# A change to a kernel

A Trainium2 kernel in Tile for eight cores. Each change is traced through the code before it is run; then its result is given, and at the end why.

## The inputs

From the reference program:

~~~python
kernel_name = 'mk_seq_postln_d1_jaxref_r8_ff2d49'
_drawn_inputs = setup_float32
def setup_float32(seed: int=0):
    np.random.seed(seed)
    _w = jnp.asarray
    def _L0_attn_setup():
        import jax, jax.numpy as jnp
        import numpy as np
        B, S, D = (2, 256, 256)
        H, G = (16, 4)
        HD = D // H
        KV = HD * G
        key = jax.random.key(0)
        ks = jax.random.split(key, 5)
        scale = 1.0 / np.sqrt(D)
        return {'x': jax.random.normal(ks[0], (B, S, D), dtype=jnp.float32), 'Wqkv': jax.random.normal(ks[1], (D, D + 2 * KV), dtype=jnp.float32) * scale, 'bqkv': jax.random.normal(ks[2], (D + 2 * KV,), dtype=jnp.float32) * 0.01, 'Wout': jax.random.normal(ks[3], (D, D), dtype=jnp.float32) * scale, 'bout': jax.random.normal(ks[4], (D,), dtype=jnp.float32) * 0.01}
    _L0_attn_in = _L0_attn_setup()
    def _L0_ffn_setup():
        import jax, jax.numpy as jnp
        import numpy as np
        GROUP_SIZE = 64
        def ternary_quant(w_fp32, g=GROUP_SIZE):
            w = w_fp32.astype(jnp.bfloat16)
            w_g = w.reshape(-1, g)
            scale = jnp.clip(jnp.mean(jnp.abs(w_g), axis=-1, keepdims=True), 1e-08, None)
            q = jnp.clip(jnp.round(w_g / scale), -1, 1)
            w_hat = (q * scale).reshape(w.shape)
            return w + jax.lax.stop_gradient(w_hat - w)
        def rms_norm(x):
            eps = jnp.finfo(x.dtype).eps.astype(jnp.float32)
            xf = x.astype(jnp.float32)
            inv = jax.lax.rsqrt(jnp.mean(xf * xf, axis=-1, keepdims=True) + eps)
            return (xf * inv).astype(x.dtype)
        key = jax.random.key(0)
        k1, k2, k3 = jax.random.split(key, 3)
        B, S, D = (2, 256, 256)
        H = 4 * D
        x = jax.random.normal(k1, (B, S, D), dtype=jnp.float32).astype(jnp.bfloat16)
        w_gate_up = jax.random.normal(k2, (2 * H, D), dtype=jnp.float32) * 0.02
        w_proj = jax.random.normal(k3, (D, H), dtype=jnp.float32) * 0.02
        return {'x': x, 'w_gate_up': w_gate_up, 'w_proj': w_proj}
    _L0_ffn_in = _L0_ffn_setup()
    _d = {'L0_attn_x': _L0_attn_in['x'], 'L0_attn_Wqkv': _L0_attn_in['Wqkv'], 'L0_attn_bqkv': _L0_attn_in['bqkv'], 'L0_attn_Wout': _L0_attn_in['Wout'], 'L0_attn_bout': _L0_attn_in['bout'], 'L0_ffn_w_gate_up': _L0_ffn_in['w_gate_up'], 'L0_ffn_w_proj': _L0_ffn_in['w_proj']}
    _x0 = _d['L0_attn_x']
    _d['L0_attn_x'] = jax.random.normal(jax.random.fold_in(jax.random.key(0), 1), (16, 256, 256), dtype=_x0.dtype)
    del _x0
    return _d
def setup_float32(seed=0):
    import zlib
    import numpy as np
    out = dict(_drawn_inputs(seed))
    spreads = {}
    factors = {'L0_attn_bqkv': 5.485, 'L0_attn_bout': 5.462}
    for name, (base, spread) in spreads.items():
        noise = np.random.default_rng([zlib.crc32(name.encode()), seed]).standard_normal(out[name].shape)
        drawn = base * np.exp(spread * noise) if base else spread * noise
        out[name] = jnp.asarray(drawn.astype(out[name].dtype))
    for name, factor in factors.items():
        out[name] = (out[name] * factor).astype(out[name].dtype)
    return out
def setup_inputs():
    return {k: jnp.asarray(v).astype(jnp.bfloat16) for k, v in setup_float32(0).items()}
~~~

## The kernel

This version passes the check below.

~~~python
from contextlib import ExitStack
from concourse import mybir, bass
from concourse.libnrt import ArmIdentity
from concourse.kernels.custom_comms.operand import get_peer_info
ALL = ("core_a", "core_b", "hbm")
BF = mybir.dt.bfloat16
F32 = mybir.dt.float32
ACT = mybir.ActivationFunctionType
ALU = mybir.AluOpType
AX = mybir.AxisListType
ET = mybir.EngineType
MAGIC = 12582912.0
ORDER = """
ident mset wkp wqp1 D D D D D D D D trx0 xe0 trx1 xe1 D D K0 wqp0 V1 bq bps Ve1 Q0 qsA bcol Ke0 Qe00 K1 Q1
Qe10 Qe01 D S0 Qe11 trx3 xe3 E0 S2 E2 trx2 qmA qrA Ke1 V0 D D S7 E7 xe2 Q2 S4 E4 Ve0 qzA wTA weA wsA V2 S1 E1
Qe20 Qe21 Q3 Qe30 Qe31 K3 S3 E3 S5 Ke3 PV00 K2 qsB S6 Ke2 PV01 E5 Ve2 E6 qmB N0 V3 S9 E9 PV10 qrB A0 S11 E11
Ae0 PV11 Ve3 N1 B0 L0 S8 E8 D A1 Ae1 S15 B1 E15 qzB wTB S10 S12 Lp0 Ln0 C0 PV20 E10 PV21 Ce0 E12 weB S13 E13
G00 L1 Lp1 Ln1 C1 wsB S14 E14 N2 A2 Ae2 Ce1 G03 a03 B2 L2 PV30 PV31 G10 N3 G02 m03 A3 Ae3 a00 Lp2 Ln2 C2 v00
m00 Ce2 q00 G01 a01 B3 L3 Lp3 m01 a02 q03 m02 Ln3 v10 G11 a11 q02 G21 a10 m10 G20 v20 q01 v11 a20 G23 a23 v23
m23 Y0 R0 i0 ip0 a21 C3 Ce3 m21 G22 a22 v22 m22 q23 q21 G30 z0 m20 m11 q11 G31 Y1 a30 m30 q30 q10 R1 i1 a31
m31 q31 zp0 o0 q20 q22 Y2 ip1 R2 i2 ip2 Y3 R3 z1 i3 ip3 zp1 z2 zp2 z3 o2 zp3 o3 o1 sd1 sd3 sd2 sd0
""".split()
ENG = dict(
Ae0="DVE", Ae1="DVE", Ae2="DVE", Ae3="DVE", Ce0="ACT", Ce1="DVE", Ce2="DVE", Ce3="DVE", Ke0="ACT", Ke1="DVE",
Ke2="DVE", Ke3="DVE", Ln0="DVE", Ln1="DVE", Ln2="ACT", Ln3="DVE", Qe00="DVE", Qe01="ACT", Qe10="DVE",
Qe11="DVE", Qe20="DVE", Qe21="DVE", Qe30="DVE", Qe31="DVE", Ve0="DVE", Ve1="ACT", Ve2="DVE", Ve3="DVE",
bcol="DVE", bq="DVE", m00="Pool", m10="DVE", m11="DVE", m20="DVE", m22="Pool", m23="DVE", o0="ACT", o1="ACT",
o2="DVE", o3="DVE", q00="ACT", q01="Pool", q02="Pool", q03="Pool", q10="ACT", q11="DVE", q20="ACT", q21="DVE",
q22="ACT", q23="ACT", q30="DVE", q31="DVE", qmA="Pool", qmB="Pool", qzA="DVE", qzB="Pool", wkp="Pool",
wqp0="Pool", wqp1="ACT", xe0="DVE", xe1="DVE", xe2="DVE", xe3="DVE")
CFG = dict(
mode0='s', nq0=4, late0=0, mode1='s', nq1=2, late1=1, mode2='s', nq2=4, late2=0, mode3='s', nq3=2, late3=1,
ev00=1, ev20=1, ev11=1, ev23=1, ev10=1, ev22=1)
def input_shard_spec():
    return {
        "L0_attn_x": (ALL, None, None),
        "L0_ffn_w_gate_up": (ALL, None),
        "L0_ffn_w_proj": (None, ALL),
    }
def kernel(tc, ins, outs):
    nc = tc.nc
    out = outs[0]
    x, wqkv, bqkv = ins["L0_attn_x"], ins["L0_attn_Wqkv"], ins["L0_attn_bqkv"]
    wout, bout = ins["L0_attn_Wout"], ins["L0_attn_bout"]
    wgu, wpj = ins["L0_ffn_w_gate_up"], ins["L0_ffn_w_proj"]
    phys = {ArmIdentity(k, n=128).logical: k for k in range(128)}
    p0 = ArmIdentity(phys[0], n=128).pa
    sum_incs = sum(get_peer_info(ArmIdentity(phys[r], n=128).pa, p0).peer_dma_mask.bit_count() for r in range(1, 8))
    with ExitStack() as es:
        cp = es.enter_context(tc.sbuf_pool(name="const", bufs=1))
        wk = es.enter_context(tc.sbuf_pool(name="work", bufs=6))
        ptp = es.enter_context(tc.sbuf_pool(name="pt", bufs=10))
        psc = es.enter_context(tc.psum_pool(name="psc", bufs=2))
        psb = es.enter_context(tc.psum_pool(name="psb", bufs=4))
        def T(shape, dt, name):
            return cp.tile(shape, dt, name=name)
        xs = T([128, 4, 256], BF, "xs")
        wq_raw = T([128, 2, 384], BF, "wq_raw")
        wl = T([128, 768], BF, "wl")
        brow = T([1, 384], BF, "brow")
        borow = T([1, 256], BF, "borow")
        wo = T([128, 2, 256], BF, "wo")
        ident = T([128, 128], BF, "ident")
        dz = T([128, 384], BF, "dz")
        wqp = T([128, 2, 16, 32], BF, "wqp")
        wkp = T([128, 2, 4, 32], BF, "wkp")
        ones_row = T([1, 128], BF, "ones_row")
        ones_col = T([128, 1], BF, "ones_col")
        mhalf = T([128, 1], F32, "mhalf")
        bqrow = T([1, 16, 32], BF, "bqrow")
        bkrow = T([1, 4, 32], BF, "bkrow")
        v1 = T([128, 4, 4, 17], BF, "v1")
        warm = T([128, 1], F32, "warm")
        bcol = T([128, 8], F32, "bcol")
        xT = T([128, 4, 2, 128], BF, "xT")
        kT = T([128, 4, 128], BF, "kT")
        qT = T([128, 4, 4, 128], BF, "qT")
        wall = T([128, 8, 768], BF, "wall")
        recv = T([128, 8, 4, 256], BF, "recv")
        wsend = T([128, 768], BF, "wsend")
        wabs = T([128, 12], F32, "wabs")
        wsc = T([128, 12], BF, "wsc")
        wrc = T([128, 12], F32, "wrc")
        wrt = T([128, 12, 64], BF, "wrt")
        wqz = T([128, 12, 64], BF, "wqz")
        cc = es.enter_context(tc.collective(replica_groups=[list(range(8))], shared_outs=[wall[:], recv[:]], sems=6))
        es.enter_context(tc.manual_schedule(engines={ET.PE, ET.Activation, ET.DVE, ET.Pool, ET.SP}))
        V = {"DVE": nc.vector, "Pool": nc.gpsimd}
        def copy(eng, out, in_):
            if eng == "ACT":
                nc.scalar.activation(out=out, in_=in_, func=ACT.Copy)
            else:
                V[eng].tensor_copy(out=out, in_=in_)
        flat3 = lambda t: t.rearrange("p a b -> p (a b)")
        xr = x[:, :, :].rearrange("b (j p) d -> p (b j) d", p=128)
        nc.sync.dma_start(out=xs[:, 0:2, :], in_=xr[:, 0:2, :])
        nc.scalar.dma_start(out=wq_raw[:], in_=wqkv[:, :].rearrange("(k p) n -> p k n", p=128))
        nc.sync.dma_start(out=brow[:], in_=bqkv[:].rearrange("(o n) -> o n", o=1))
        nc.sync.dma_start(out=wl[:, 0:512].rearrange("p (a d) -> p a d", a=2),
                          in_=wgu[:, :].rearrange("(a p) d -> p a d", p=128))
        nc.sync.dma_start(out=wl[:, 512:768].rearrange("p (a d) -> p a d", a=2),
                          in_=wpj[:, :].rearrange("(a p) d -> p a d", p=128))
        nc.sync.dma_start(out=xs[:, 2:4, :], in_=xr[:, 2:4, :])
        nc.sync.dma_start(out=wo[:], in_=wout[:, :].rearrange("(k p) n -> p k n", p=128))
        nc.sync.dma_start(out=borow[:], in_=bout[:].rearrange("(o n) -> o n", o=1))
        slots = {}
        def bank(name, shape, dt=F32):
            if name not in slots:
                slots[name] = psb.tile(shape, dt, name=name, tag="b")
            return slots[name]
        def pair(name):
            if name not in slots:
                slots[name] = psc.tile([128, 2, 512], F32, name=name, tag="sc")
            return slots[name]
        tasks = {}
        def task(name, fn, alloc=None):
            tasks[name] = (fn, alloc)
        def layer(name, alloc=None):
            def deco(fn):
                task(name, fn, alloc)
                return fn
            return deco
        @layer("ident")
        def _():
            nc.gpsimd.memset(ident[:], 1.0)
            nc.gpsimd.affine_select(out=ident[:], in_=ident[:], compare_op=ALU.is_equal, fill=0.0,
                                    base=0, pattern=[[-1, 128]], channel_multiplier=1)
        @layer("mset")
        def _():
            nc.vector.memset(warm[:], 0.0)
            nc.vector.memset(dz[:], 1.0)
            nc.vector.memset(bqrow[:], 0.0)
            nc.vector.memset(bkrow[:], 0.0)
            nc.vector.memset(bkrow[:, :, 16:17], 1.0)
            nc.vector.memset(ones_row[:], 1.0)
            nc.vector.memset(wqp[:, :, :, 16:32], 0.0)
            nc.vector.memset(wkp[:, :, :, 16:32], 0.0)
            nc.vector.memset(v1[:, :, :, 16:17], 1.0)
            nc.vector.memset(ones_col[:], 1.0)
            nc.vector.memset(mhalf[:], -0.5)
            nc.scalar.activation(out=warm[:], in_=warm[:], func=ACT.Exp)
        task("wkp", lambda e: copy(e, wkp[:, :, :, 0:16],
                                   wq_raw[:, :, 256:320].rearrange("p k (g d) -> p k g d", d=16)))
        for k in range(2):
            task(f"wqp{k}", lambda e, k=k: copy(e, wqp[:, k, :, 0:16],
                                                wq_raw[:, k, 0:256].rearrange("p (h d) -> p h d", d=16)))
        @layer("bq")
        def _(e):
            copy(e, bqrow[:, :, 0:16], brow[:, 0:256].rearrange("p (h d) -> p h d", d=16))
            copy(e, bkrow[:, :, 0:16], brow[:, 256:320].rearrange("p (h d) -> p h d", d=16))
        @layer("bps", lambda: bank("bps", [128, 512]))
        def _():
            bps = bank("bps", [128, 512])
            for c in range(4):
                nc.tensor.matmul(bps[:, c:c + 1], lhsT=flat3(bqrow[:, 4 * c:4 * c + 4, :]), rhs=ones_row[:, 0:1],
                                 start=True, stop=True)
            nc.tensor.matmul(bps[:, 4:5], lhsT=flat3(bkrow[:]), rhs=ones_row[:, 0:1], start=True, stop=True)
        task("bcol", lambda e: copy(e, bcol[:, 0:5], slots["bps"][:, 0:5]))
        def projections(u):
            tpn, kpn, qpn, vpn = f"tp{u}", f"kp{u}", f"qp{u}", f"vp{u}"
            @layer(f"trx{u}", lambda: bank(tpn, [128, 2, 128], BF))
            def _():
                tp = bank(tpn, [128, 2, 128], BF)
                for kc in range(2):
                    nc.tensor.transpose(tp[:, kc, :], xs[:, u, kc * 128:(kc + 1) * 128], ident[:])
            task(f"xe{u}", lambda e: copy(e, xT[:, u], slots[tpn][:]))
            @layer(f"K{u}", lambda: bank(kpn, [128, 512]))
            def _():
                kp = bank(kpn, [128, 512])
                for kc in range(2):
                    nc.tensor.matmul(kp[:, 0:128], lhsT=flat3(wkp[:, kc]), rhs=xT[:, u, kc, :],
                                     start=(kc == 0), stop=(kc == 1))
            @layer(f"Ke{u}")
            def _(e):
                if e == "ACT":
                    nc.scalar.activation(out=kT[:, u], in_=slots[kpn][:, 0:128], func=ACT.Identity, bias=bcol[:, 4:5])
                else:
                    nc.vector.tensor_scalar(out=kT[:, u], in0=slots[kpn][:, 0:128], scalar1=bcol[:, 4:5],
                                            scalar2=None, op0=ALU.add)
            @layer(f"Q{u}", lambda: bank(qpn, [128, 512]))
            def _():
                qp = bank(qpn, [128, 512])
                for c in range(4):
                    for kc in range(2):
                        nc.tensor.matmul(qp[:, c * 128:(c + 1) * 128], lhsT=flat3(wqp[:, kc, 4 * c:4 * c + 4, :]),
                                         rhs=xT[:, u, kc, :], start=(kc == 0), stop=(kc == 1))
            def q_evac(e, h):
                qp = slots[qpn]
                if e == "ACT":
                    for c in (2 * h, 2 * h + 1):
                        nc.scalar.activation(out=qT[:, u, c, :], in_=qp[:, c * 128:(c + 1) * 128], func=ACT.Identity,
                                             bias=bcol[:, c:c + 1])
                else:
                    nc.vector.tensor_tensor(
                        out=qT[:, u, 2 * h:2 * h + 2, :],
                        in0=qp[:, h * 256:(h + 1) * 256].rearrange("p (c t) -> p c t", c=2),
                        in1=bcol[:, 2 * h:2 * h + 2].unsqueeze(2).to_broadcast([128, 2, 128]), op=ALU.add)
            task(f"Qe{u}0", lambda e: q_evac(e, 0))
            task(f"Qe{u}1", lambda e: q_evac(e, 1))
            @layer(f"V{u}", lambda: bank(vpn, [128, 512]))
            def _():
                vp = bank(vpn, [128, 512])
                nc.tensor.matmul(vp[:, 0:64], lhsT=ones_row[:], rhs=brow[:, 320:384], start=True, stop=False)
                for kc in range(2):
                    nc.tensor.matmul(vp[:, 0:64], lhsT=xT[:, u, kc, :], rhs=wq_raw[:, kc, 320:384],
                                     start=False, stop=(kc == 1))
            task(f"Ve{u}", lambda e: copy(e, v1[:, u, :, 0:16], slots[vpn][:, 0:64].rearrange("p (g d) -> p g d", d=16)))
        def quant(h, g0, g1):
            n = g1 - g0
            G = slice(g0, g1)
            raw = wl[:].rearrange("p (g e) -> p g e", e=64)[:, G]
            bc = lambda t: t[:, G].unsqueeze(2).to_broadcast([128, n, 64])
            wtn = "wT" + h
            @layer("qs" + h)
            def _():
                nc.vector.tensor_reduce(out=wabs[:, G], in_=raw, axis=AX.X, op=ALU.add, apply_absolute_value=True)
                nc.vector.tensor_scalar(out=wsc[:, G], in0=wabs[:, G], scalar1=1.0 / 64, scalar2=1e-8,
                                        op0=ALU.mult, op1=ALU.max)
                nc.vector.reciprocal(out=wrc[:, G], in_=wsc[:, G])
            task("qm" + h, lambda e: V[e].tensor_tensor(out=wrt[:, G], in0=raw, in1=bc(wrc), op=ALU.mult))
            @layer("qr" + h)
            def _():
                nc.vector.tensor_scalar(out=wrt[:, G], in0=wrt[:, G], scalar1=MAGIC, scalar2=MAGIC,
                                        op0=ALU.add, op1=ALU.subtract)
                nc.vector.tensor_scalar(out=wrt[:, G], in0=wrt[:, G], scalar1=1.0, scalar2=-1.0,
                                        op0=ALU.min, op1=ALU.max)
            task("qz" + h, lambda e: V[e].tensor_tensor(out=wqz[:, G], in0=wrt[:, G], in1=bc(wsc), op=ALU.mult))
            @layer("wT" + h, lambda: bank(wtn, [128, n * 64], BF))
            def _():
                wt = bank(wtn, [128, n * 64], BF)
                wqf = wqz[:].rearrange("p g e -> p (g e)")
                for a in range(2):
                    if h == "A":
                        for kc in range(2):
                            nc.tensor.transpose(wt[:, kc * 256 + a * 128: kc * 256 + a * 128 + 128],
                                                wqf[:, a * 256 + kc * 128: a * 256 + kc * 128 + 128], ident[:])
                    else:
                        nc.tensor.transpose(wt[:, a * 128:(a + 1) * 128], wqf[:, 512 + a * 128: 640 + a * 128], ident[:])
            task("we" + h, lambda: nc.vector.tensor_copy(out=wsend[:, g0 * 64:g1 * 64], in_=slots[wtn][:]))
            @layer("ws" + h)
            def _():
                sem = cc.sems[0 if h == "A" else 5]
                dst, src = wall[:, :, g0 * 64:g1 * 64], wsend[:, g0 * 64:g1 * 64]
                inc = cc.remote_dma_broadcast_einops(dst, src, remote_sem=sem, repeat="R p f -> S p R f")
                cc.wait_inc(sem, inc, acquire=[dst])
        pts = {}
        def attention(i):
            u, gp, kb = i // 4, (i // 2) % 2, i % 2
            b = u // 2
            scn = f"sc{i}"
            @layer(f"S{i}", lambda: pair(scn))
            def _():
                sc = pair(scn)
                for k in range(2):
                    r = slice(32 * (2 * gp + k), 32 * (2 * gp + k) + 32)
                    nc.tensor.matmul(sc[:, k, :], lhsT=kT[r, 2 * b + kb, :], rhs=flat3(qT[r, u]), start=True, stop=True)
            @layer(f"E{i}")
            def _():
                pts[i] = ptp.tile([128, 2, 4, 128], BF, name="pt", tag="pt")
                nc.scalar.activation(out=pts[i][:].rearrange("p i c t -> p (i c t)"), in_=flat3(slots[scn][:]),
                                     func=ACT.Exp, scale=1.0 / 16)
            if kb == 1:
                pvn = f"pv{u}"
                @layer(f"PV{u}{gp}", (lambda: bank(pvn, [128, 512])) if gp == 0 else None)
                def _():
                    pv = bank(pvn, [128, 512])[:, 0:272].rearrange("p (h e) -> p h e", e=17)
                    for k in range(2):
                        for c in range(4):
                            for kk in range(2):
                                nc.tensor.matmul(pv[:, 4 * c + 2 * gp + k, :], lhsT=pts[4 * u + 2 * gp + kk][:, k, c, :],
                                                 rhs=v1[:, 2 * b + kk, 2 * gp + k, :], start=(kk == 0), stop=(kk == 1))
        def rsqrt_in(src, mul, eps, tag):
            r = wk.tile([128, 1], F32, name=tag, tag=tag)
            nc.vector.tensor_scalar(out=r[:], in0=src, scalar1=mul, scalar2=eps, op0=ALU.mult, op1=ALU.add)
            return r
        def pow_half(r):
            nc.gpsimd.tensor_tensor(out=r[:], in0=r[:], in1=mhalf[:], op=ALU.pow)
        def ln_stats(src, tag):
            st = wk.tile([128, 6], F32, name="st" + tag, tag="st" + tag)
            nc.vector.bn_stats(out=st[:], in_=src)
            mv = wk.tile([128, 2], F32, name="mv" + tag, tag="mv" + tag)
            nc.vector.bn_aggr(out=mv[:], in_=st[:])
            return mv, rsqrt_in(mv[:, 1:2], 1.0, 1e-5, "r" + tag)
        def ln_apply(e, dst, src, mv, r, tag):
            if e == "ACT":
                nmr = wk.tile([128, 1], F32, name="n" + tag, tag="n" + tag)
                nc.vector.tensor_scalar(out=nmr[:], in0=mv[:, 0:1], scalar1=r[:], scalar2=-1.0, op0=ALU.mult, op1=ALU.mult)
                nc.scalar.activation(out=dst, in_=src, func=ACT.Identity, scale=r[:], bias=nmr[:])
            else:
                nc.vector.tensor_scalar(out=dst, in0=src, scalar1=mv[:, 0:1], scalar2=r[:],
                                        op0=ALU.subtract, op1=ALU.mult)
        def post(u):
            otn, yn, xtn, y2n = f"ot{u}", f"y{u}", f"xt{u}", f"y2{u}"
            st = {}
            x1 = T([128, 256], BF, f"x1_{u}")
            x1T = T([128, 2, 128], BF, f"x1T_{u}")
            @layer(f"N{u}")
            def _():
                pv = slots[f"pv{u}"][:, 0:272].rearrange("p (h e) -> p h e", e=17)
                rs = wk.tile([128, 16, 1], F32, name="rs", tag="rs")
                nc.vector.reciprocal(out=rs[:], in_=pv[:, :, 16:17])
                st["on"] = wk.tile([128, 16, 16], BF, name="on", tag="on")
                nc.vector.tensor_tensor(out=st["on"][:], in0=pv[:, :, 0:16], in1=rs[:].to_broadcast([128, 16, 16]),
                                        op=ALU.mult)
            @layer(f"A{u}", lambda: bank(otn, [128, 2, 128], BF))
            def _():
                ot = bank(otn, [128, 2, 128], BF)
                onf = st["on"][:].rearrange("p h d -> p (h d)")
                for k in range(2):
                    nc.tensor.transpose(ot[:, k, :], onf[:, k * 128:(k + 1) * 128], ident[:])
            @layer(f"Ae{u}")
            def _(e):
                st["oT"] = wk.tile([128, 2, 128], BF, name="oT", tag="oT")
                copy(e, st["oT"][:], slots[otn][:])
            @layer(f"B{u}", lambda: bank(yn, [128, 512]))
            def _():
                y = bank(yn, [128, 512])[:, 0:256]
                nc.tensor.matmul(y, lhsT=ident[:], rhs=xs[:, u, :], start=True, stop=False)
                nc.tensor.matmul(y, lhsT=ones_row[:], rhs=borow[:], start=False, stop=False)
                for k in range(2):
                    nc.tensor.matmul(y, lhsT=st["oT"][:, k, :], rhs=wo[:, k, :], start=False, stop=(k == 1))
            @layer(f"L{u}")
            def _():
                st["a"] = ln_stats(slots[yn][:, 0:256], "a")
            task(f"Lp{u}", lambda: pow_half(st["a"][1]))
            task(f"Ln{u}", lambda e: ln_apply(e, x1[:], slots[yn][:, 0:256], *st["a"], "a"))
            @layer(f"C{u}", lambda: bank(xtn, [128, 2, 128], BF))
            def _():
                xt = bank(xtn, [128, 2, 128], BF)
                for k in range(2):
                    nc.tensor.transpose(xt[:, k, :], x1[:, k * 128:(k + 1) * 128], ident[:])
            task(f"Ce{u}", lambda e: copy(e, x1T[:], slots[xtn][:]))
            mode, nq, late = CFG[f"mode{u}"], CFG[f"nq{u}"], CFG[f"late{u}"]
            w = 1024 // nq
            hT = T([128, 8, 128], BF, f"hT{u}")
            hs = T([128, 8, 128], BF, f"hs{u}")
            def ffn(h):
                gun = f"gu{u}{h}"
                hh = flat3(hT[:, h * 8 // nq:(h + 1) * 8 // nq, :])
                hq = flat3(hs[:, h * 8 // nq:(h + 1) * 8 // nq, :])
                p = {}
                def alloc():
                    if late:
                        t = pair(gun)
                        return t[:, 0, 0:w], t[:, 1, 0:w]
                    if nq == 2:
                        return bank(gun, [128, 512])[:], bank(gun + "u", [128, 512])[:]
                    t = bank(gun, [128, 512])
                    return t[:, 0:w], t[:, w:2 * w]
                @layer(f"G{u}{h}", lambda: (pair(gun) if late else bank(gun, [128, 512])))
                def _():
                    p["gu"] = alloc()
                    for dst, base in zip(p["gu"], (0, 4)):
                        for i in range(8 // nq):
                            c = h * 8 // nq + i
                            for k in range(2):
                                o = k * 256 + (c % 2) * 128
                                nc.tensor.matmul(dst[:, i * 128:(i + 1) * 128], lhsT=wall[:, base + c // 2, o:o + 128],
                                                 rhs=x1T[:, k, :], start=(k == 0), stop=(k == 1))
                @layer(f"a{u}{h}")
                def _():
                    if mode == "t":
                        p["s"] = wk.tile([128, 512], F32, name="th", tag="th")[:, 0:w]
                        nc.scalar.activation(out=p["s"], in_=p["gu"][0], func=ACT.Tanh, scale=0.5)
                    else:
                        p["s"] = wk.tile([128, 512], BF, name="sg", tag="sg")[:, 0:w]
                        nc.scalar.activation(out=p["s"], in_=p["gu"][0], func=ACT.Silu)
                @layer(f"v{u}{h}")
                def _():
                    p["v"] = wk.tile([128, 512], BF, name="uv", tag="uv")[:, 0:w]
                    nc.scalar.activation(out=p["v"], in_=p["gu"][1], func=ACT.Copy)
                @layer(f"m{u}{h}")
                def _(e="DVE"):
                    if mode == "t":
                        nc.vector.scalar_tensor_tensor(out=p["s"], in0=p["s"], scalar=1.0, in1=p["gu"][0],
                                                       op0=ALU.add, op1=ALU.mult)
                    V[e].tensor_tensor(out=hh, in0=p["s"], in1=p.get("v", p["gu"][1]), op=ALU.mult)
                @layer(f"q{u}{h}")
                def _(e):
                    if e == "ACT":
                        nc.scalar.activation(out=hq, in_=hh, func=ACT.Square)
                    else:
                        V[e].tensor_tensor(out=hq, in0=hh, in1=hh, op=ALU.mult)
            for h in range(nq):
                ffn(h)
            @layer(f"Y{u}", lambda: bank(y2n, [128, 512]))
            def _():
                y2 = bank(y2n, [128, 512])
                for c in range(8):
                    nc.tensor.matmul(y2[:, 0:256], lhsT=hT[:, c, :], rhs=wall[:, c, 512:768],
                                     start=(c == 0), stop=(c == 7))
            @layer(f"R{u}")
            def _():
                for c in range(8):
                    nc.tensor.matmul(slots[y2n][:, 256:257], lhsT=hs[:, c, :], rhs=ones_col[:],
                                     start=(c == 0), stop=(c == 7))
            @layer(f"i{u}")
            def _():
                st["i"] = rsqrt_in(slots[y2n][:, 256:257], 1.0 / 1024,
                                   1.1920929e-07 * (4.0 if mode == "t" else 1.0), "ri")
            task(f"ip{u}", lambda: pow_half(st["i"]))
            @layer(f"z{u}")
            def _():
                st["z"] = wk.tile([128, 256], F32, name="z", tag="z")
                nc.vector.scalar_tensor_tensor(out=st["z"][:], in0=slots[y2n][:, 0:256], scalar=st["i"][:],
                                               in1=x1[:], op0=ALU.mult, op1=ALU.add)
                st["b"] = ln_stats(st["z"][:], "b")
            task(f"zp{u}", lambda: pow_half(st["b"][1]))
            task(f"o{u}", lambda e: ln_apply(e, recv[:, 0, u, :], st["z"][:], *st["b"], "b"))
            @layer(f"sd{u}")
            def _():
                sem = cc.sems[1 + u]
                for arm in tc.SwitchCoreId([ET.Pool], n=128):
                    rank = arm.logical % 8
                    if rank == 0:
                        cc.wait_inc(sem, sum_incs, acquire=[recv[:, :, u, :]])
                    else:
                        peer = get_peer_info(arm.pa, ArmIdentity(phys[arm.logical - rank], n=128).pa)
                        cc.remote_dma(recv[:, rank, u, :], recv[:, 0, u, :], remote_sem=sem, pid=peer.peer_pid,
                                      routing_id=peer.peer_routing_id, dma_engine_mask=peer.peer_dma_mask)
                for arm in tc.SwitchCoreId([ET.SP], n=128):
                    if arm.logical % 8 == 0:
                        nc.sync.dma_start(out=outr[:, :, u, :], in_=recv[:, :, u, :])
        outr = out[:, :, :].rearrange("(r b) (j p) d -> p r (b j) d", r=8, p=128)
        for u in range(4):
            projections(u)
            post(u)
        quant("A", 0, 8)
        quant("B", 8, 12)
        for i in range(16):
            attention(i)
        PE_TASKS = ("trx", "K", "Q", "V", "S", "PV", "A", "B", "C", "G", "Y", "R", "wT", "bps")
        PE_SKIP = ("Ke", "Qe", "Ve", "Ae", "Ce")
        is_pe = lambda n: n == "D" or (n.startswith(PE_TASKS) and not n.startswith(PE_SKIP))
        for k, n in enumerate(ORDER):
            if n == "D":
                nxt = next((m for m in ORDER[k + 1:] if m != "D" and is_pe(m)), None)
                alloc = tasks[nxt][1] if nxt else None
                if nxt and nxt.startswith(("PV", "R")) and not alloc:
                    spare = slots[f"pv{nxt[2]}" if nxt[0] == "P" else f"y2{nxt[1]}"]
                    nc.tensor.matmul(spare[:, 272:512], lhsT=dz[:, 0:128], rhs=dz[:, 128:368], start=True, stop=True)
                elif alloc:
                    t = alloc()
                    ap = t[:]
                    if len(ap.shape) == 3:
                        ap = flat3(ap)
                    if ap.dtype == BF:
                        ap = ap.bitcast(F32)
                        nc.tensor.matmul(ap[:, 0:128], lhsT=dz[:, 0:128], rhs=dz[:, 128:256], start=True, stop=True)
                        nc.tensor.matmul(ap[:, 0:128], lhsT=dz[:, 0:128], rhs=dz[:, 128:256], start=True, stop=True)
                    else:
                        nc.tensor.matmul(ap[:, 0:256], lhsT=dz[:, 0:128], rhs=dz[:, 128:384], start=True, stop=True)
                continue
            fn = tasks[n][0]
            if n in ENG:
                fn(ENG[n])
            else:
                fn()
~~~

## The check

Each version is built for the chip and then run in the instruction-level simulator with its race detector on. The run must end, and the outputs must be finite and agree with the reference within bounds. A version can fail by a data race, a semaphore race, a deadlock, NaN or inf, wrong values, a read of memory that it has not written, or a refusal by the build. The simulator fills memory that was never written with NaN and refuses most reads of bytes that still belong to an earlier tile. Tile gives a tile its slot at its first write; tiles of one tag take their slots in the order in which the code first writes them, while other ready work may be reordered; a deadlock over slots is found when the kernel is built. The race detector takes semaphore waits and drains, with what follows from them, as order. Queue order serves between TensorE's matmuls and transposes, except in the row-tile case below; on another engine it does not order a compute instruction's write after an earlier compute instruction's read, whatever the distance. It also counts as data races, when nothing orders them, two engines on one PSUM bank and 32-partition quadrant, reads included; two matmuls from different row tiles of one tiling mode into one bank and quadrant; and two Pool instructions in which different Q7 cores both read or both write the same 16 partitions, the cores being counted from each operand's start partition. A wait on an engine's compute instruction covers its earlier compute instructions. Most reads of SBUF or PSUM bytes last written under another tensor's name are refused, padding included.

## Change 1, to the kernel above

~~~diff
--- before.py
+++ after.py
@@ -11,26 +11,28 @@
 ET = mybir.EngineType
 MAGIC = 12582912.0
 ORDER = """
-ident mset wkp wqp1 D D D D D D D D trx0 xe0 trx1 xe1 D D K0 wqp0 V1 bq bps Ve1 Q0 qsA bcol Ke0 Qe00 K1 Q1
-Qe10 Qe01 D S0 Qe11 trx3 xe3 E0 S2 E2 trx2 qmA qrA Ke1 V0 D D S7 E7 xe2 Q2 S4 E4 Ve0 qzA wTA weA wsA V2 S1 E1
-Qe20 Qe21 Q3 Qe30 Qe31 K3 S3 E3 S5 Ke3 PV00 K2 qsB S6 Ke2 PV01 E5 Ve2 E6 qmB N0 V3 S9 E9 PV10 qrB A0 S11 E11
-Ae0 PV11 Ve3 N1 B0 L0 S8 E8 D A1 Ae1 S15 B1 E15 qzB wTB S10 S12 Lp0 Ln0 C0 PV20 E10 PV21 Ce0 E12 weB S13 E13
-G00 L1 Lp1 Ln1 C1 wsB S14 E14 N2 A2 Ae2 Ce1 G03 a03 B2 L2 PV30 PV31 G10 N3 G02 m03 A3 Ae3 a00 Lp2 Ln2 C2 v00
-m00 Ce2 q00 G01 a01 B3 L3 Lp3 m01 a02 q03 m02 Ln3 v10 G11 a11 q02 G21 a10 m10 G20 v20 q01 v11 a20 G23 a23 v23
-m23 Y0 R0 i0 ip0 a21 C3 Ce3 m21 G22 a22 v22 m22 q23 q21 G30 z0 m20 m11 q11 G31 Y1 a30 m30 q30 q10 R1 i1 a31
-m31 q31 zp0 o0 q20 q22 Y2 ip1 R2 i2 ip2 Y3 R3 z1 i3 ip3 zp1 z2 zp2 z3 o2 zp3 o3 o1 sd1 sd3 sd2 sd0
+mset ident D D D D D D D D trx0 xe0 wkp wqp1 bq trx1 D D D D bps xe1 wqp0 Q1 qsA bcol Qe10 D D K1 Qe11 trx3
+xe3 D D Q0 K0 Ke1 S7 D D D trx2 sQ1 E7 qmA qsB Qe00 xe2 Q3 Qe01 sQ0 S5 Qe30 E5 Ke0 D D D V0 Q2 Qe21 fa Qe31
+qmB Qe20 S6 E6 D K3 sQ3 S4 Ke3 K2 D V3 Ke2 D D D S14 sK fc Ve0 qrB V1 E4 V2 E14 D D S2 E2 Ve2 sQ2 fb fd S9 qzB
+D D D D wTB E9 weB D S3 E3 F2 Ve1 D D D D D D D FT S12 S8 F3 guard D PV10 E8 qrA qzA Ve3 D PV11 N1 D wTA S11
+weA wsA E12 D D A1 Ae1 E11 D D S1 B1 L1 Lp1 E1 S0 E0 D D PV20 S13 E13 D PV00 D S15 E15 D D PV01 PV30 D D D S10
+E10 Ln1 C1 PV31 N0 A0 Ce1 G10 Ae0 v10 a10 N3 wsB A3 Ae3 B0 L0 B3 L3 PV21 G11 N2 A2 Lp0 Ln0 D D C0 Lp3 Ln3 D C3
+Ae2 B2 Ce3 a11 G30 Ce0 v30 m10 m11 q11 G31 a30 a31 q10 L2 Lp2 Y1 Ln2 C2 Ce2 G01 R1 m30 G03 a03 m31 q31 G02 a02
+v02 G21 a01 i1 ip1 z1 q30 m03 m01 m02 q02 G00 a00 m00 a21 zp1 o1 q01 q00 q03 G20 m21 q21 Y0 R0 i0 a20 m20 Y3
+R3 i3 ip0 z0 q20 Y2 R2 i2 ip3 z3 ip2 z2 zp0 zp3 zp2 o0 o3 sd3 o2 sd1 sd2 sd0
 """.split()
 ENG = dict(
-Ae0="DVE", Ae1="DVE", Ae2="DVE", Ae3="DVE", Ce0="ACT", Ce1="DVE", Ce2="DVE", Ce3="DVE", Ke0="ACT", Ke1="DVE",
-Ke2="DVE", Ke3="DVE", Ln0="DVE", Ln1="DVE", Ln2="ACT", Ln3="DVE", Qe00="DVE", Qe01="ACT", Qe10="DVE",
-Qe11="DVE", Qe20="DVE", Qe21="DVE", Qe30="DVE", Qe31="DVE", Ve0="DVE", Ve1="ACT", Ve2="DVE", Ve3="DVE",
-bcol="DVE", bq="DVE", m00="Pool", m10="DVE", m11="DVE", m20="DVE", m22="Pool", m23="DVE", o0="ACT", o1="ACT",
-o2="DVE", o3="DVE", q00="ACT", q01="Pool", q02="Pool", q03="Pool", q10="ACT", q11="DVE", q20="ACT", q21="DVE",
-q22="ACT", q23="ACT", q30="DVE", q31="DVE", qmA="Pool", qmB="Pool", qzA="DVE", qzB="Pool", wkp="Pool",
-wqp0="Pool", wqp1="ACT", xe0="DVE", xe1="DVE", xe2="DVE", xe3="DVE")
+Ae0="ACT", Ae1="DVE", Ae2="ACT", Ae3="DVE", Ce0="DVE", Ce1="DVE", Ce2="ACT", Ce3="DVE", Ke0="DVE", Ke1="ACT",
+Ke2="DVE", Ke3="ACT", Ln0="DVE", Ln1="DVE", Ln2="DVE", Ln3="DVE", Qe00="ACT", Qe01="DVE", Qe10="ACT",
+Qe11="ACT", Qe20="DVE", Qe21="DVE", Qe30="ACT", Qe31="DVE", Ve0="ACT", Ve1="DVE", Ve2="DVE", Ve3="ACT",
+bcol="ACT", bq="DVE", fa="Pool", fb="DVE", fc="Pool", fd="Pool", m02="Pool", m10="Pool", m30="DVE", o0="DVE",
+o1="DVE", o2="DVE", o3="DVE", q00="DVE", q01="Pool", q02="DVE", q03="Pool", q10="ACT", q11="Pool", q20="ACT",
+q21="Pool", q30="DVE", q31="ACT", qmA="DVE", qmB="Pool", qzA="DVE", qzB="DVE", sK="Pool", sQ0="DVE",
+sQ1="ACT", sQ2="DVE", sQ3="DVE", wkp="ACT", wqp0="Pool", wqp1="DVE", xe0="DVE", xe1="ACT", xe2="ACT",
+xe3="DVE")
 CFG = dict(
-mode0='s', nq0=4, late0=0, mode1='s', nq1=2, late1=1, mode2='s', nq2=4, late2=0, mode3='s', nq3=2, late3=1,
-ev00=1, ev20=1, ev11=1, ev23=1, ev10=1, ev22=1)
+mode0='s', nq0=4, late0=0, mode1='s', nq1=2, late1=1, mode2='s', nq2=2, late2=1, mode3='s', nq3=2, late3=1,
+ev12=1, ev13=1, ev22=1, ev23=1, ev02=1, ev30=1, ev33=1, ev10=1)
 def input_shard_spec():
     return {
         "L0_attn_x": (ALL, None, None),
@@ -49,7 +51,7 @@
     with ExitStack() as es:
         cp = es.enter_context(tc.sbuf_pool(name="const", bufs=1))
         wk = es.enter_context(tc.sbuf_pool(name="work", bufs=6))
-        ptp = es.enter_context(tc.sbuf_pool(name="pt", bufs=10))
+        ptp = es.enter_context(tc.sbuf_pool(name="pt", bufs=16))
         psc = es.enter_context(tc.psum_pool(name="psc", bufs=2))
         psb = es.enter_context(tc.psum_pool(name="psb", bufs=4))
         def T(shape, dt, name):
@@ -429,7 +431,68 @@
         quant("B", 8, 12)
         for i in range(16):
             attention(i)
-        PE_TASKS = ("trx", "K", "Q", "V", "S", "PV", "A", "B", "C", "G", "Y", "R", "wT", "bps")
+        fl = {}
+        sqs = T([128, 5, 512], BF, "sqs")
+        fmx = T([128, 1], BF, "fmx")
+        flag = T([1, 1], mybir.dt.int32, "flag")
+        ff = T([1, 1], F32, "ff")
+        def sq_task(name, i, src):
+            @layer(name)
+            def _(e):
+                if e == "ACT":
+                    nc.scalar.activation(out=sqs[:, i], in_=src, func=ACT.Square)
+                else:
+                    V[e].tensor_tensor(out=sqs[:, i], in0=src, in1=src, op=ALU.mult)
+        for u in range(4):
+            sq_task(f"sQ{u}", u, flat3(qT[:, u]))
+        sq_task("sK", 4, flat3(kT[:]))
+        def add_task(name, o, i):
+            task(name, lambda e: V[e].tensor_tensor(out=sqs[:, o], in0=sqs[:, o], in1=sqs[:, i], op=ALU.add))
+        add_task("fa", 0, 1)
+        add_task("fb", 2, 3)
+        add_task("fc", 0, 4)
+        add_task("fd", 0, 2)
+        @layer("F2")
+        def _():
+            nc.vector.tensor_reduce(out=fmx[:], in_=sqs[:, 0], axis=AX.X, op=ALU.max)
+        @layer("FT", lambda: bank("ft", [128, 512], BF))
+        def _():
+            nc.tensor.transpose(bank("ft", [128, 512], BF)[0:1, 0:128], fmx[:], ident[:])
+        @layer("F3")
+        def _():
+            nc.vector.tensor_reduce(out=ff[:], in_=slots["ft"][0:1, 0:128], axis=AX.X, op=ALU.max)
+            nc.vector.tensor_scalar(out=flag[:], in0=ff[:], scalar1=64.0, scalar2=None, op0=ALU.is_gt)
+        def guard(scored):
+            unsafe = nc.values_load(flag[0:1, 0:1], engines=(ET.PE, ET.Activation, ET.DVE), min_val=0, max_val=1)
+            with tc.If(unsafe > 0, preferred_fallthrough_block=False):
+                sm = psb.tile([128, 512], F32, name="sm", tag="b")
+                mt = psb.tile([128, 128], BF, name="mt", tag="b")
+                mpad = T([128, 128], BF, "mpad")
+                nc.vector.memset(mpad[:], 0.0)
+                for u in range(4):
+                    for c in range(4):
+                        for g in range(4):
+                            r = slice(32 * g, 32 * g + 32)
+                            nc.tensor.matmul(sm[:, 0:256], lhsT=qT[r, u, c, :],
+                                             rhs=flat3(kT[r, 2 * (u // 2):2 * (u // 2) + 2, :]), start=True, stop=True)
+                            mx = wk.tile([128, 1], F32, name="mx", tag="mx")
+                            nc.vector.tensor_reduce(out=mx[:], in_=sm[:, 0:256], axis=AX.X, op=ALU.max)
+                            nc.vector.tensor_scalar(out=mpad[:, 32 * g + 16:32 * g + 17], in0=mx[:], scalar1=-1.0,
+                                                    scalar2=None, op0=ALU.mult)
+                        nc.tensor.transpose(mt[:], mpad[:], ident[:])
+                        nc.vector.tensor_tensor(out=qT[:, u, c, :], in0=qT[:, u, c, :], in1=mt[:], op=ALU.add)
+                for i in scored:
+                    u, gp, kb = i // 4, (i // 2) % 2, i % 2
+                    for k in range(2):
+                        r = slice(32 * (2 * gp + k), 32 * (2 * gp + k) + 32)
+                        if i in pts:
+                            dst = sm[:]
+                        else:
+                            dst = slots[f"sc{i}"][:, k, :]
+                        nc.tensor.matmul(dst, lhsT=kT[r, 2 * (u // 2) + kb, :], rhs=flat3(qT[r, u]), start=True, stop=True)
+                        if i in pts:
+                            nc.scalar.activation(out=flat3(pts[i][:, k]), in_=dst, func=ACT.Exp, scale=1.0 / 16)
+        PE_TASKS = ("trx", "K", "Q", "V", "S", "PV", "A", "B", "C", "G", "Y", "R", "wT", "bps", "FT")
         PE_SKIP = ("Ke", "Qe", "Ve", "Ae", "Ce")
         is_pe = lambda n: n == "D" or (n.startswith(PE_TASKS) and not n.startswith(PE_SKIP))
         for k, n in enumerate(ORDER):
@@ -451,6 +514,9 @@
                     else:
                         nc.tensor.matmul(ap[:, 0:256], lhsT=dz[:, 0:128], rhs=dz[:, 128:384], start=True, stop=True)
                 continue
+            if n == "guard":
+                guard([int(m[1:]) for m in ORDER[:k] if m[0] == "S"])
+                continue
             fn = tasks[n][0]
             if n in ENG:
                 fn(ENG[n])
~~~

### Trace

**Step 1. The hunks.**
- `ORDER`: a new emission order, with `sQ*`, `sK`, `fa`–`fd`, `F2`, `FT`, `F3`, `guard`. It moves first writes on tags "sc" (2 slots), "b" (4 slots), "pt", "sg" and "uv".
- `ENG`: new engines, among them `bcol` on ACT and `m02`, `m10` on Pool.
- `CFG`: unit 2 becomes `nq2=2, late2=1`, so `gu20` and `gu21` move to tag "sc".
- `ptp`: 10 to 16 buffers, 12 KiB more per partition.
- New tiles `sqs`, `fmx`, `flag`, `ff`; tasks that square `qT` and `kT`, sum and reduce; PSUM tile `ft`.
- `guard`: a runtime `If` with `sm`, `mt`, `mpad`, `mx`. `FT` joins `PE_TASKS`, and the loop dispatches `guard`.

**Step 2. Are producers before consumers in the new order?**
`mset` (dz, pads) precedes the first `D`; `ident` precedes `trx0`. `wkp`, `wqp1`, `bq` precede `bps`; `wqp0` and `xe1` precede `Q1`; `bcol` precedes `Qe10`.
S7 needs kT[1] and qT[1]: `Ke1`, `Qe10`, `Qe11` come earlier. S5 uses the same. S6 and S4 need kT[0]: `Ke0` is earlier. S14 needs kT[2], and `Ke2` stands just before it. S9 needs kT[3] and qT[2], present by then.
PV10 reads pts 4, 5 and v1[0:2]: `E5`, `E4`, `Ve0`, `Ve1` precede it. PV20 needs 8 and 9, PV00 0 and 1, PV30 12 and 13, PV31 14 and 15, PV21 10 and 11; each E stands earlier. All sixteen S and E appear once.

**Step 3. Does tag "b" ever need a fifth slot?**
Beginning: tp1 and bps, then qp1 after `xe1`. Next kp1, qp0, kp0 together; then qp0, kp0, tp2; then qp0, kp0, qp3; then vp0, kp2, vp3. That is at most three.
Around the guard: `Ve3` stands after it, so vp3 is live with ft; `sm` and `mt` make four even if ft is counted, and `F3`, ft's last reader, precedes.
After it: y1 (until `Ln1`), pv2, pv0, pv3 are four. `Ln1` precedes `C1`, so xt1 is the fourth. `N0` frees pv0 before `A0` takes ot0: pv2, pv3, xt1, ot0. `Ce1` frees xt1.
Late: y21, gu01, gu03, gu02 are four; G21 and G20 use "sc" now, and G00 follows `m03 m01 m02`. Y0, Y3, Y2 make three. No fifth.

**Step 4. Tag "sc": does `S11` wait for an `E12` that stands after it?**
S12 and S8 hold both slots through the guard. Then `E8` stands before `S11`, and `E12` after. S11 can have S8's slot, since slots come from a free pool and not by rotation. S1 then needs `E12` or `E11`, and both precede it.
G10, G11, then G30: `v10 a10` have freed gu10. G31 needs gu11: `a11` and `m11` precede. G21 takes gu30's slot after `v30`, `a30`. G20 takes gu31's after `a31`, `m31`.

**Step 5. "sg", "uv", "pt".**
Ten `a` tasks use six buffers. The seventh, `a01`, reuses a10's buffer after `m10`; the tenth, `a20`, reuses a31's after `m31`. "uv" has three tiles. "pt" has sixteen tiles in sixteen buffers, so none is reused and the guard may rewrite any of them.

**Step 6. Engine legality.**
m10 and m02 on Pool would touch PSUM without a `v` copy, through `p.get("v", p["gu"][1])`. `v10` and `v02` both run first, so both inputs are in SBUF. q11, q21, q01, q03 read `hT`; `sK`, `fa`, `fc`, `fd` read SBUF. Every `q` has an `ENG` entry; an unlisted `m` defaults to DVE. `bcol` on ACT is a Copy out of PSUM into fp32, which ScalarE may read.

**Step 7. The flag chain.**
sQ1 and sQ0 precede `fa`; `sK` follows Ke0–Ke3; `fc` follows both; sQ3 and sQ2 precede `fb`; `fd` follows, then `F2`. All five slices of `sqs` are fully written, 512 columns each. `fmx` is a bf16 max, no sum. `FT` writes row 0, columns 0:128 of ft, exactly what `F3` reads. `flag` is written before `values_load`.

**Step 8. Dummy matmuls.**
For `FT`, ft is [128,512] bf16, bitcast to 256 fp32 columns, and 128 are written. `D PV11` and `D D PV01` take the spare path: columns 272:512 of pv1 and pv0, after the closed groups of PV10 and PV00. Clearing bits leaves data intact, and later PV groups start with `start=True` on their own columns.

**Step 9. Is the guarded branch taken, and would it hurt?**
q and k have spread about 1, since weights are scaled by 1/16. The sum is four q squares plus one k square, a chi-square of five; its maximum over about 65,000 entries per core is near 30 to 35, below 64. The branch is skipped, and bf16 error does not bridge that gap. Without a maximum shift, scores are scaled by 1/16 and Exp stays small.

**Step 10. Hazards inside the branch.**
Does `sm` receive two row tiles at once? Rows 32g change with each g, but the reduce reads `sm` between them, and the next matmul waits for that read. In the rescoring loop the Exp separates the two k. S12 and S8, not yet in `pts`, go to separate banks by k, each on the same row tile as the original write. `mpad` is cleared in full before its first transpose.
Pool is not among the three engines of `values_load`, and nothing inside is issued on it. How the builder balances semaphores over a skipped `If` is not printed; the verdict does not rest on it.

**Step 11. Tail and space.**
`o*` precedes each `sd*`; every receive keeps its own semaphore, as do `wsA` and `wsB`. wsA precedes G10 and wsB precedes Y1. SBUF growth is roughly 18 KiB on a small total.

**Step 12. Forecast.**
No fault was found. The riskiest new access is `sm`/`mt` in "b" with vp3 live, closed by four slots and by `F3` preceding `guard`; next is S11's slot, closed by `E8` before it. The version is expected to pass, the residual risk being the `If` itself.

Verdict before the run: it passes the check (chance of passing: 77 in 100).

### Result

The version passed the check.

## Why change 1 passed

A near version deadlocked:

~~~text
concourse.bass_interp.DeadlockException: Deadlock detected!
Tile sm_449 (needed by I-446, BassTileConditionalBlock from kernel.py::467) is waiting for a slot of tag 'b' of pool 'psb' (bufs=4); only 1 of that tag's slots is held (by vp3_344), but this control-flow block can't start until as many are free as its body uses.
If the tiles on a line above must be live at the same time, raise bufs= for their tag or give some of them another tag.
Core 0, ins I-870, InstMatmult from kernel.py::516 deadlocked waiting for instruction I-863, InstMatmult from kernel.py::493 to start in instruction I-870
[cut]
~~~

From that version to this one:

~~~diff
--- before.py
+++ after.py
@@ -466,4 +466,6 @@
             unsafe = nc.values_load(flag[0:1, 0:1], engines=(ET.PE, ET.Activation, ET.DVE), min_val=0, max_val=1)
             with tc.If(unsafe > 0, preferred_fallthrough_block=False):
+                sm = psb.tile([128, 512], F32, name="sm", tag="b")
+                mt = psb.tile([128, 128], BF, name="mt", tag="b")
                 mpad = T([128, 128], BF, "mpad")
                 nc.vector.memset(mpad[:], 0.0)
@@ -472,5 +474,4 @@
                         for g in range(4):
                             r = slice(32 * g, 32 * g + 32)
-                            sm = psb.tile([128, 512], F32, name="sm", tag="b")
                             nc.tensor.matmul(sm[:, 0:256], lhsT=qT[r, u, c, :],
                                              rhs=flat3(kT[r, 2 * (u // 2):2 * (u // 2) + 2, :]), start=True, stop=True)
@@ -479,5 +480,4 @@
                             nc.vector.tensor_scalar(out=mpad[:, 32 * g + 16:32 * g + 17], in0=mx[:], scalar1=-1.0,
                                                     scalar2=None, op0=ALU.mult)
-                        mt = psb.tile([128, 128], BF, name="mt", tag="b")
                         nc.tensor.transpose(mt[:], mpad[:], ident[:])
                         nc.vector.tensor_tensor(out=qT[:, u, c, :], in0=qT[:, u, c, :], in1=mt[:], op=ALU.add)
@@ -487,6 +487,5 @@
                         r = slice(32 * (2 * gp + k), 32 * (2 * gp + k) + 32)
                         if i in pts:
-                            sr = psb.tile([128, 512], F32, name="sr", tag="b")
-                            dst = sr[:]
+                            dst = sm[:]
                         else:
                             dst = slots[f"sc{i}"][:, k, :]
~~~

The riskiest place is `guard` on tag "b", which has four slots. `V3` writes vp3 before `guard`, and its only reader, `Ve3`, stands after it, so vp3 keeps a slot throughout. By the message, a control-flow block "can't start until as many are free as its body uses".

Here the body makes just two "b" tiles, `sm` and `mt`, named once at the top of the `If`. `F3`, the last reader of ft, precedes `guard`, so vp3 leaves three slots free, and two are enough. Even with ft still held, two would remain.

The near version called `psb.tile` inside the loops: 4·4·4 = 64 `sm`, 16 `mt` and, with eight of the ten scored units already in `pts`, 16 `sr` tiles. Its message shows only vp3_344 holding a slot and the block still waiting, so it asked for more than three, likely all four. vp3 cannot be released before `Ve3`, behind the block, so the wait is a cycle. Hoisting the two tiles and writing `dst = sm[:]` removes it.

Reusing `sm` stays ordered inside the branch, because each matmul waits for the preceding reduce or Exp. Whether the simulator ever entered that branch is not shown.

On a chip. No chip run of this version is shown, and a pass in the simulator leaves that open.

The trace in hindsight. The forecast was right. Step 3 decided it: vp3 live plus `sm` and `mt` fits in four slots even with ft. It did not state the rule that the block needs slots of tag "b" free for both `sm` and `mt` before it starts, which comes from the message.

Step 3, "Y0, Y3, Y2 make three", is not the count in code order: there `z0`, the last reader of y20, precedes `Y2`, so two are live. Step 9, "about 65,000 entries", counts the padding: 64 unpadded rows times 512 columns give 32,768 five-term sums.

Step 9's untaken branch is an estimate. Step 10 left the builder's handling of the skipped `If` open; the pass settles that for the path the run took.

To carry over. When a runtime `If` takes tiles from a shared tag, count the slots that the tiles made in its whole body use and compare them with those free at its start, including tiles whose last reader stands after the block. Tiles allocated inside loops in the body can raise that need to the whole tag.
